# A change to a kernel

A Trainium2 kernel in raw Bass. Each change is traced through the code before it is run; then its result is given, and at the end why.

## The inputs

From the reference program:

~~~python
kernel_name = 'mk_seq_preln_d1_jaxref_r8_3b5cac'
_drawn_inputs = setup_inputs
def setup_inputs(seed: int=0):
    np.random.seed(seed)
    _w = jnp.asarray
    def _L0_attn_setup():
        import jax, jax.numpy as jnp
        import numpy as np
        B, T, C, H = (2, 256, 128, 16)
        D = C // H
        def _alibi_slopes(n_heads):
            return 2.0 ** (-(8.0 / n_heads) * jnp.arange(1, n_heads + 1, dtype=jnp.float32))
        key = jax.random.key(seed)
        k1, k2, k3 = jax.random.split(key, 3)
        return {'x': jax.random.normal(k1, (B, T, C), dtype=jnp.float32), 'w_attn': jax.random.normal(k2, (C, 3 * C), dtype=jnp.float32) * 0.02, 'b_attn': jnp.zeros((3 * C,), dtype=jnp.float32), 'w_proj': jax.random.normal(k3, (C, C), dtype=jnp.float32) * 0.02, 'b_proj': jnp.zeros((C,), dtype=jnp.float32)}
    _L0_attn_in = _L0_attn_setup()
    def _L0_ffn_setup():
        import jax, jax.numpy as jnp
        import numpy as np
        TEMPERATURE = 0.5
        CAPACITY_FACTOR = 1.25
        TOP_K = 1
        key = jax.random.key(seed)
        ks = jax.random.split(key, 5)
        B, S, D, H, E = (4, 256, 128, 256, 8)
        s = 0.02
        return {'x': jax.random.normal(ks[0], (B, S, D), jnp.float32), 'gate_w': jax.random.normal(ks[1], (E, D), jnp.float32) * s, 'gate_b': jnp.zeros((E,), jnp.float32), 'rms_w': jnp.ones((E,), jnp.float32), 'w1': jax.random.normal(ks[2], (E, D, H), jnp.float32) * s, 'b1': jnp.zeros((E, H), jnp.float32), 'w2': jax.random.normal(ks[3], (E, H, D), jnp.float32) * s, 'b2': jnp.zeros((E, D), jnp.float32)}
    _L0_ffn_in = _L0_ffn_setup()
    _d = {'L0_attn_x': _L0_attn_in['x'], 'L0_attn_w_attn': _L0_attn_in['w_attn'], 'L0_attn_b_attn': _L0_attn_in['b_attn'], 'L0_attn_w_proj': _L0_attn_in['w_proj'], 'L0_attn_b_proj': _L0_attn_in['b_proj'], 'L0_ffn_gate_w': _L0_ffn_in['gate_w'], 'L0_ffn_gate_b': _L0_ffn_in['gate_b'], 'L0_ffn_rms_w': _L0_ffn_in['rms_w'], 'L0_ffn_w1': _L0_ffn_in['w1'], 'L0_ffn_b1': _L0_ffn_in['b1'], 'L0_ffn_w2': _L0_ffn_in['w2'], 'L0_ffn_b2': _L0_ffn_in['b2']}
    _x0 = _d['L0_attn_x']
    _d['L0_attn_x'] = jax.random.normal(jax.random.fold_in(jax.random.key(seed), 1), (4, 512, 128), dtype=_x0.dtype)
    del _x0
    return _d
def setup_inputs(seed=0):
    import zlib
    import numpy as np
    out = dict(_drawn_inputs(seed))
    spreads = {'L0_attn_b_attn': (0.0, 0.392),
     'L0_attn_b_proj': (0.0, 0.1),
     'L0_ffn_gate_b': (0.0, 0.8),
     'L0_ffn_rms_w': (1.0, 0.6),
     'L0_ffn_b1': (0.0, 0.1),
     'L0_ffn_b2': (0.0, 0.1)}
    factors = {'L0_attn_w_attn': 4.022, 'L0_ffn_gate_w': 8.0}
    for name, (base, spread) in spreads.items():
        noise = np.random.default_rng([zlib.crc32(name.encode()), seed]).standard_normal(out[name].shape)
        drawn = base * np.exp(spread * noise) if base else spread * noise
        out[name] = jnp.asarray(drawn.astype(out[name].dtype))
    for name, factor in factors.items():
        out[name] = (out[name] * factor).astype(out[name].dtype)
    return out
~~~

## The kernel

This version passes the check below. Parts that the changes do not touch are left out, as marked.

~~~python
from contextlib import ExitStack
from concourse import mybir
ALU = mybir.AluOpType
ACT = mybir.ActivationFunctionType
AX = mybir.AxisListType
F32 = mybir.dt.float32
F32R = mybir.dt.float32r
BF16 = mybir.dt.bfloat16
I32 = mybir.dt.int32
P = 128
QUADS = 4
QR = P // QUADS
# ... lines 13 to 20 left out
V_BANKS, A_BANKS = 3, 3
# ... lines 22 to 24 left out
MAX_ROWS = MAX_D * ROW_D + CONST_TERM
C_IDENT, C_MASK, C_KEY, C_QUERY, C_QUAD, C_CORNER = 0, 128, 640, 1152, 1156, 1160
PLACES = 16
EARLY_PLAN = {
    "max": (-1, 0, 2, 3, 4, 5, 6, 8, 9, 9, 11), "take_max": (12,),
# ... lines 30 to 37 stand in the diff
    "exp": (4, 5, 6, 7, 8, 9, 10, 10, 13, 15), "pv": (12, 15), "pv_last": (0,),
}
STAGES = {
    "y_low": (2, 14, 0), "y_high": (0, 4, 1), "y_norm": (0, 5, 1), "attention": (0, 7, 1),
    "z_norm": (0, 13, 1), "z": (0, 15, 1), "logits": (2, 4, 1), "route": (3, 4, 1), "gates": (3, 15, 1),
# ... lines 43 to 49 stand in the diff
TILES = (5, 1, 5, 5)
LAST_TILES = (2, 2, 4)
FFN1_AT = (1, 1, 2, 2, 4)
FFN2_AT = (4, 7, 9, 11, 14)
FFN_TAIL_AT, LOGITS_TAIL_AT = 4, 8
# ... lines 55 to 62 stand in the diff
    D = C // H
    NT = w2.shape[1]
    E = (columns.shape[1] - NT - 2) // 2
    TB = T // P
    SETS = H // QUADS
# ... lines 68 to 70 left out
    UNITS = len(EXP_UNITS)
# ... lines 72 to 75 left out
    assert C == P and T == 512 and D == 8 and NT == 16
    MAX_UNITS = [(3, (0,)), (2, (0,)), (3, (1,)), (2, (1,)), (1, (0, 1)), (3, (2,)), (2, (2,)),
                 (3, (3,)), (2, (3,)), (1, (2, 3)), (0, (0, 1, 2, 3))]
    KEY_BLOCKS = [[0], [1, 3], [2]]
    KIND_AT = [0, 512, 1024]
    PCOLS = 1280
    with ExitStack() as ctx:
        def sb(name, shape, dt=F32):
            return ctx.enter_context(nc.sbuf_tensor(name, shape, dt))
        def bank(name):
            return ctx.enter_context(nc.psum_tensor(name, [P, 512], F32))
        def sem(name):
            return ctx.enter_context(nc.semaphore(name))
        cst = sb("cst", [P, C_QUAD + QUADS])
        ident = cst[:, C_IDENT:C_IDENT + P]
        zeros = sb("zeros", [P, T])
        ident_bf = sb("ident_bf", [P, P], BF16)
# ... lines 93 to 97 left out
        w1_hi = sb("w1_hi", [P, NT * P], F32R)
        w1_lo = sb("w1_lo", [P, NT * P], F32R)
        w2_sb = sb("w2_sb", [P, NT, C])
        cols_sb = sb("cols_sb", [P, 2 * E + NT + 2])
        gate_sb = cols_sb[:, 0:E]
        b2_cols = cols_sb[:, E:2 * E]
        b1_cols = cols_sb[:, 2 * E:2 * E + NT]
        bq = cols_sb[:, 2 * E + NT:2 * E + NT + 1]
        bk = cols_sb[:, 2 * E + NT + 1:2 * E + NT + 2]
        gate_parts = sb("gate_parts", [P, 2 * E], F32R)
        rows_sb = sb("rows_sb", [P, 2 * C + 2 * E])
        bv_rows = rows_sb[:, 0:C]
        b_proj_rows = rows_sb[:, C:2 * C]
# ... lines 111 to 116 stand in the diff
        rstd1 = sb("rstd1", [P, TB])
        xn = sb("xn", [P, TB, C])
        xT_hi = sb("xT_hi", [P, T], F32R)
        xT_lo = sb("xT_lo", [P, T], F32R)
        q_full = sb("q_full", [P, T])
        k_full = sb("k_full", [P, T])
        q_hi = sb("q_hi", [P, T], F32R)
        q_lo = sb("q_lo", [P, T], F32R)
        k_hi = sb("k_hi", [P, T], F32R)
        k_lo = sb("k_lo", [P, T], F32R)
        q_stack = [sb(f"q_stack{i}", [P, SETS, T], F32R) for i in range(2)]
        k_stack = sb("k_stack", [P, SETS, QUADS, T], F32R)
# ... lines 129 to 134 left out
        unused = sb("unused", [P, V_BANKS, T], BF16)
# ... lines 136 to 138 left out
        corner = probs[:, 1, 0, 0:T]
        y_raw = sb("y_raw", [P, 2, T])
        rden = sb("rden", [P, 2, TB * QUADS, 2])
        y_norm = sb("y_norm", [P, TB * C])
        yT = sb("yT", [P, T])
        x_res = sb("x_res", [P, TB, C])
        xb_res = sb("xb_res", [P, TB, C])
        x2 = [sb(f"x2_{i}", [P, TB, C]) for i in range(2)]
# ... lines 147 to 159 left out
        gate = [sb(f"gate{i}", [P, TB]) for i in range(2)]
        hidden = sb("hidden", [P, HB, T])
        w1_sb = hidden[:, 0:NT * P // T, :].rearrange("p n t -> p (n t)")
        x_next = hidden[:, NT * P // T, :].rearrange("p (n c) -> p n c", n=TB)
        ffn_T = sb("ffn_T", [P, T])
        result = sb("result", [P, TB, C])
        v_ring = [bank(f"v_ring{i}") for i in range(V_BANKS)]
        a_ring = [bank(f"a_ring{i}") for i in range(A_BANKS)]
        pv_bank = bank("pv_bank")
        ffn_bank = bank("ffn_bank")
# ... lines 170 to 177 left out
        rows_loaded = sem("rows_loaded")
# ... lines 179 to 183 left out
        first_q_loaded = sem("first_q_loaded")
# ... lines 185 to 187 left out
        stored = sem("stored")
        wa_split = sem("wa_split")
        w1_split = sem("w1_split")
        w2_split = sem("w2_split")
        hidden_split = sem("hidden_split")
        v_const = sem("v_const")
# ... lines 194 to 199 stand in the diff
        e_filled = sem("e_filled")
        e_freed = sem("e_freed")
        g_filled = sem("g_filled")
        g_freed = sem("g_freed")
        dve_step = sem("dve_step")
# ... lines 205 to 208 left out
        q_split = sem("q_split")
        k_split = sem("k_split")
# ... lines 211 to 231 left out
        ffn2_done = sem("ffn2_done")
        b2_ready = sem("b2_ready")
        ffn_evacuated = sem("ffn_evacuated")
        result_ready = sem("result_ready")
        x_view = x.rearrange("b (n p) c -> b p n c", p=P)
        out_view = out.rearrange("b (n p) c -> b p n c", p=P)
# ... lines 238 to 267 left out
        def send_q(queue, g, part, s, loaded):
            queue.dma_start(q_stack[0][g::ROW_Q, s, :].bitcast(F32), part[s::SETS, :].bitcast(F32)).then_inc(loaded, 16)
        def inverse_sqrt(engine, settle, y, src, scale, eps, v, t, fused=False):
# ... lines 271 to 284 left out
        def _(sp):
            def load_x(b):
                if b >= 1:
                    sp.wait_ge(xn_ready, b)
                sp.dma_start(x_in[:], x_view[b]).then_inc(x_loaded, 16)
            def load_x_next():
                sp.dma_start(x_next, x_view[1]).then_inc(x_next_loaded, 16)
            def load_residual(b):
                if b >= 1:
                    sp.wait_ge(xb_ready, b)
                sp.dma_start(x_res[:], x_view[b]).then_inc(xres_loaded, 16)
            def load_q(b):
                if b >= 2:
                    sp.wait_ge(e_filled, UNITS * SETS * (b - 1))
                    sp.dma_start(q_stack[b % 2][MAX_ROWS:MAX_ROWS + 2 * ROW_D - CONST_TERM:ROW_Q, :, :].bitcast(F32),
                                 zeros[0:2 * QUADS * SETS, :]).then_inc(q_loaded, 16)
                if b == 1:
                    sp.wait_ge(q_const, SETS * (b + 1))
                for g, part in ((0, 0), (1, 0), (2, 1)):
                    sp.wait_ge(q_split, 2 * b + part + 1)
                    sp.dma_start(q_stack[b % 2][g::ROW_Q, :, :].bitcast(F32),
                                 (q_hi, q_lo)[part][:].bitcast(F32)).then_inc(q_loaded, 16)
            def load_rest_of_q(sets):
                sp.wait_ge(q_split, 2)
                for s in sets:
                    for g, part in ((0, q_hi), (1, q_hi), (2, q_lo)):
                        send_q(sp, g, part, s, q_loaded)
            def load_k(b, half, quads=range(QUADS)):
                if b == 0:
                    sp.wait_ge(k_const, QUADS * (half + 1))
                else:
                    sp.wait_ge(e_filled, UNITS * (SETS * (b - 1) + 2 * half + 2))
                sp.wait_ge(k_split, 2 * b + 1)
                for q in quads:
                    for g in (0, 2):
                        send_k(sp, k_hi, half, g, q, k_loaded[half][q])
            def load_max(b, s):
                sp.wait_ge(m_ready, SETS * b + s + 1)
                send_max(sp, MAX_ROWS, m_hi, b, s)
                if (b, s) != (0, 0):
                    send_max(sp, MAX_ROWS + ROW_D, m_lo, b, s)
            def store(b):
                sp.wait_ge(result_ready, b + 1)
                sp.dma_start(out_view[b], result[:]).then_inc(stored, 16)
            load_x(0)
            sp.dma_start(cst[:, C_KEY:], consts[:, C_KEY:C_CORNER]).then_inc(cst_loaded, 16)
            sp.dma_start(w_attn_sb[:], w_attn).then_inc(wa_loaded, 16)
            sp.dma_start(corner, consts[:, C_CORNER:]).then_inc(corner_loaded, 16)
            sp.dma_start(cst[:, C_MASK:C_KEY], consts[:, C_MASK:C_KEY]).then_inc(mask_loaded, 16)
            sp.dma_start(cols_sb[:], columns).then_inc(rows_loaded, 16)
            sp.dma_start(rows_sb[:], rows.to_broadcast([P, rows.shape[1]])).then_inc(rows_loaded, 16)
            load_x_next()
            sp.dma_start(w1_sb[:], w1).then_inc(w1_loaded, 16)
            load_k(0, 0, [0])
            sp.wait_ge(q_const, SETS)
# ... lines 340 to 345 stand in the diff
            load_max(0, 0)
            for b in range(B):
                for s in range(SETS):
                    if s == 0 and b >= 1:
# ... lines 350 to 353 left out
                    if s == 1 and b >= 2:
                        store(b - 2)
# ... lines 356 to 359 left out
                        load_max(*next_set(b, s))
                    if b == 0 and s == 0:
                        load_rest_of_q((SETS - 1,))
                        load_residual(0)
# ... lines 364 to 371 stand in the diff
                pool.tensor_copy(hi, src).then_inc(done, 1)
                pool.wait_ge(done, step + 1)
                pool.tensor_tensor(lo, src, hi.bitcast(F32), ALU.subtract).then_inc(done, 1)
            def split_low(b, part):
                full, hi, lo, parts, loads, count = (
                    (k_full, k_hi, k_lo, k_split, k_low_loaded[0] + k_low_loaded[1], K_LOW_LOADS * b),
                    (q_full, q_hi, q_lo, q_split, [q_loaded], q_count(b)))[part]
                pool.wait_ge(parts, 2 * b + 1)
                if b >= 1:
                    for loaded in loads:
                        pool.wait_ge(loaded, count)
# ... lines 383 to 386 left out
            def load_k_low(b, half):
# ... lines 388 to 391 left out
                pool.wait_ge(k_split, 2 * b + 2)
# ... lines 393 to 395 left out
            def settle(ins):
                steps[0] += 1
                ins.then_inc(pool_step, 1)
                pool.wait_ge(pool_step, steps[0])
            def x_rstd(b):
                pool.wait_ge(x_stats_ready, b + 1)
                inverse_sqrt(pool, settle, rstd1[:], mv1[:, :, 1], 1.0, EPS_LN, var[:, 0, :], var[:, 1, :])
                pool.sem_inc(x_rstd_ready, 1)
            def z_rstd(b):
                pool.wait_ge(z_stats_ready, b + 1)
                inverse_sqrt(pool, settle, rstd2[:], mv2[:, :, 1], 1.0, EPS_LN, var[:, 0, :], var[:, 1, :])
                pool.sem_inc(z_rstd_ready, 1)
# ... lines 408 to 412 left out
            def norm_logits(b):
                pool.wait_ge(square_ready, b + 1)
                inverse_sqrt(pool, settle, inverse_rms[:], mean_square[:], 1.0 / E, EPS_F32, var[:, 0, :], var[:, 1, :])
                settle(pool.tensor_tensor(lg2[:], lg[:], inverse_rms[:].unsqueeze(2).to_broadcast([P, TB, E]), ALU.mult))
                pool.tensor_tensor(lg[:], lg2[:], rms_rows.unsqueeze(1).to_broadcast([P, TB, E]),
                                   ALU.mult).then_inc(logits_normed, 1)
            pool.memset(zeros[:], 0.0).then_inc(zeros_set, 1)
            pool.wait_ge(zeros_set, 1)
            pool.affine_select(out=ident, in_=zeros[:, 0:P], compare_op=ALU.not_equal, fill=1.0, base=0,
                               pattern=[[1, P]], channel_multiplier=-1).then_inc(ident_set, 1)
            pool.affine_select(out=ident_bf[:], in_=zeros[:, 0:P], compare_op=ALU.not_equal, fill=1.0, base=0,
# ... lines 424 to 429 stand in the diff
                set_ones(v_ones[0], e)
            load_k_low(0, 0)
            load_k_low(0, 1)
            settle(pool.memset(v_ones[1][:], 0.0))
            for e in range(2):
                set_ones(v_ones[1], e)
            def residual(b):
# ... lines 437 to 439 left out
                pool.tensor_tensor(xb_res[:], x_res[:], b_proj_rows.unsqueeze(1).to_broadcast([P, TB, C]),
                                   ALU.add).then_inc(xb_ready, 1)
            for b in range(B):
                for s in range(SETS):
                    if b == 0 and s == 0:
                        pool.wait_ge(w1_loaded, 16)
                        split(w1_sb[:], w1_hi[:], w1_lo[:], w1_split, 0)
                        pool.wait_ge(rows_loaded, 32)
# ... lines 448 to 469 left out
        def _(act):
# ... lines 471 to 474 left out
            def exp_unit(b, s, unit):
# ... lines 476 to 480 left out
                cols = 128 * sum(TB - j for j in KEY_BLOCKS[kind])
# ... lines 482 to 489 left out
            def gelu_tile(b, m):
                n = NT * b + m
                act.wait_ge(g_filled, n + 1)
                if b == 0 and m == 0:
                    act.wait_ge(rows_loaded, 32)
                    act.wait_ge(w1_split, 2)
                if n >= HB:
                    act.wait_ge(ffn2_done, n - HB + 1)
                act.activation(hidden[:, n % HB, :], a_bank()[:], ACT.Gelu,
                               bias=b1_cols[:, m:m + 1]).then_inc(g_freed, 1)
            def evacuate_ffn(b):
                act.wait_ge(ffn2_done, NT * (b + 1))
                if b == 0:
                    act.wait_ge(b2_ready, 1)
                else:
                    act.wait_ge(result_ready, b)
                act.activation(ffn_T[:], ffn_bank[:], ACT.Identity, bias=b2_sum[:, 0:1]).then_inc(ffn_evacuated, 1)
            def gate_exponentials(b):
                act.wait_ge(gate_in, b + 1)
                act.activation(lge[:], lg2[:], ACT.Exp, scale=2.0).then_inc(gate_exp, 1)
            def split_high(b, part):
                full, hi, ready, parts, loads, count = (
                    (k_full, k_hi, k_ready, k_split, k_loaded[0] + k_loaded[1], K_LOADS * b),
                    (q_full, q_hi, q_ready, q_split, [q_loaded], q_count(b)))[part]
                act.wait_ge(ready, b)
                if b >= 1:
# ... lines 516 to 521 stand in the diff
                                   bias=cst[:, C_QUERY + s:C_QUERY + s + 1]).then_inc(q_const, 1)
            def k_constants(half, quads):
                for q in quads:
                    act.activation(k_stack[:, 2 * half:2 * half + 2, q, :],
                                   cst[:, C_KEY:C_KEY + T].unsqueeze(1).to_broadcast([P, 2, T]),
                                   ACT.Copy, scale=cst[:, C_QUAD + q:C_QUAD + q + 1]).then_inc(k_const, 1)
            act.wait_ge(zeros_set, 1)
            act.activation(lge[:], zeros[:, 0:TB * E].rearrange("p (n e) -> p n e", n=TB), ACT.Exp)
            act.wait_ge(cst_loaded, 16)
            k_constants(0, (0, 1))
            act.wait_ge(wa_loaded, 16)
            act.activation(w_attn_hi[:], w_attn_sb[:], ACT.Copy).then_inc(wa_split, 1)
# ... lines 534 to 547 stand in the diff
            send_max(act, MAX_ROWS + ROW_D, m_lo, 0, 0)
            for b in range(B):
                for s in range(SETS):
                    if s == 1 and b >= 2:
                        evacuate_ffn(b - 2)
                    fb, tiles = chunk(b, s)
                    for i, m in enumerate(tiles):
# ... lines 555 to 557 left out
                    if s == 0 and b >= 1 and not tiles:
# ... lines 559 to 561 left out
                    for unit in range(UNITS):
                        exp_unit(b, s, unit)
                        for stage, of in due(SCALAR_STAGES, b, s, unit, B):
                            if stage == "gates":
                                gate_exponentials(of)
# ... lines 567 to 569 left out
                                split_high(of, 1)
            evacuate_pv(B - 1, 1)
            for m in range(sum(LAST_TILES), NT):
                gelu_tile(B - 2, m)
            for m in range(NT):
# ... lines 575 to 583 stand in the diff
            a_uses = []
            def v_bank():
                n = uses[0]
                uses[0] += 1
                if n >= V_BANKS:
                    pe.wait_ge(v_freed, n - V_BANKS + 1)
                return v_ring[n % V_BANKS]
            def a_bank(freed, count):
                n = len(a_uses)
                a_uses.append((freed, count))
# ... lines 594 to 596 left out
            def split_product(dst, lhs, rhs):
                pe.matmul(dst, lhs[0], rhs[0], start=True, stop=False)
                pe.matmul(dst, lhs[0], rhs[1], start=False, stop=False)
                return pe.matmul(dst, lhs[1], rhs[0], start=False, stop=True)
# ... lines 601 to 606 stand in the diff
                    pe.wait_ge(ident_set, 1)
                dst = v_bank()
                for n in range(TB):
                    last = pe.transpose(dst[:, n * P:(n + 1) * P], xn[:, n, :], ident)
                last.then_inc(v_filled, 1)
            def project_qk(b, part):
                pe.wait_ge(xT_ready, b + 1)
                if b == 0:
                    pe.wait_ge(wa_split, 2)
                cols = slice(part * C, (part + 1) * C)
                dst = v_bank()
                split_product(dst[:], (w_attn_hi[:, cols], w_attn_lo[:, cols]),
                              (xT_hi[:], xT_lo[:])).then_inc(v_filled, 1)
            def project_v(b):
                cols = slice(2 * C, 3 * C)
                dst = v_bank()
                for n in range(TB):
                    tok = slice(n * P, (n + 1) * P)
                    last = split_product(dst[:, tok], (xT_hi[:, tok], xT_lo[:, tok]),
                                         (w_attn_hi[:, cols], w_attn_lo[:, cols]))
                last.then_inc(v_filled, 1)
            def max_unit(b, s, k):
                if k == 0 and b < 2 and s == 0:
                    pe.wait_ge(q_const, SETS * (b + 1))
                if k == 0 and b == 0 and s % 2 == 0:
                    pe.wait_ge(k_const, QUADS * (s // 2 + 1))
                if k == 0 and b == 0 and s == 0:
                    pe.wait_ge(first_q_loaded, Q_LOADS)
# ... lines 635 to 642 left out
                cols = P * (n + 1)
                dst = v_bank()[:, 0:len(quads) * cols].rearrange("p (q t) -> p q t", t=cols)
                pe.matmul(dst, q_stack[b % 2][:, s, n * P:(n + 1) * P],
                          k_stack[:, s, quads[0]:quads[-1] + 1, 0:cols], start=True, stop=True).then_inc(v_filled, 1)
            def transpose_max(b, s):
                n = SETS * b + s
                pe.wait_ge(max_ready, n + 1)
                dst = v_bank()
                pe.transpose(dst[0:TB * QUADS, 0:P], row_max[:, n % 2, :], ident).then_inc(v_filled, 1)
            def exp_unit(b, s, k):
                n = SETS * b + s
                kind, quads = EXP_UNITS[k]
                if n == 0 and kind == 1:
                    pe.wait_ge(mask_ready, 2)
                if k == 0:
                    pe.wait_ge(m_loaded, 32 * (n + 1))
                dst = a_bank(e_freed, UNITS * n + k + 1)
                at = 0
                diagonals = []
                for q in quads:
                    for j in KEY_BLOCKS[kind]:
                        last = pe.matmul(dst[:, at:at + P * (TB - j)], k_stack[:, s, q, j * P:(j + 1) * P],
# ... lines 665 to 668 left out
                if kind == 0:
                    last.then_inc(e_filled, 1)
                    return
                blocks = len(diagonals)
                step = diagonals[-1]
# ... lines 674 to 676 left out
            def pv(b, s, kind):
# ... lines 678 to 691 left out
                for j in KEY_BLOCKS[kind]:
                    cols = P * (TB - j)
                    for q in range(QUADS):
                        last = pe.matmul(pv_bank[QR * q:QR * (q + 1), j * P:T], v_ones[b % 2][:, j, s, q, :],
# ... lines 696 to 699 left out
                if kind == KINDS - 1:
                    last.then_inc(pv_done, 1)
            def transpose_y(b, half):
                pe.wait_ge(pv_evacuated, 2 * b + half + 1)
                dst = v_bank()
                for n in range(TB):
                    last = pe.transpose(dst[:, n * P:(n + 1) * P], y_raw[:, half, n * P:(n + 1) * P], ident)
                last.then_inc(v_filled, 1)
            def transpose_y_norm(b):
                pe.wait_ge(y_norm_ready, 2 * (b + 1))
                dst = v_bank()
                for n in range(TB):
                    last = pe.transpose(dst[:, n * P:(n + 1) * P], y_norm[:, n * P:(n + 1) * P], ident)
                last.then_inc(v_filled, 1)
            def project_y(b):
# ... lines 715 to 717 left out
                dst = v_bank()
                for n in range(TB):
                    last = pe.matmul(dst[:, n * P:(n + 1) * P], yT[:, n * P:(n + 1) * P], w_proj_sb[:],
                                     start=True, stop=True)
                last.then_inc(v_filled, 1)
            def transpose_z(b):
                pe.wait_ge(z_ready, b + 1)
                dst = v_bank()
                for n in range(TB):
                    last = pe.transpose(dst[:, n * P:(n + 1) * P], z[:, n, :], ident)
                last.then_inc(v_filled, 1)
            def logits(b):
# ... lines 730 to 732 left out
                dst = v_bank()
                for n in range(TB):
# ... lines 735 to 737 left out
                    last = pe.matmul(sums, zT_lo[:, tok], gate_parts[:], start=False, stop=True)
                last.then_inc(v_filled, 1)
            def ffn1(b, m):
# ... lines 741 to 743 left out
                dst = a_bank(g_freed, n + 1)
                cols = slice(m * P, (m + 1) * P)
                split_product(dst[:], (w1_hi[:, cols], w1_lo[:, cols]), (zT_hi[:], zT_lo[:])).then_inc(g_filled, 1)
            def ffn2(b, m):
# ... lines 748 to 751 left out
                if b >= 1 and m == 0:
                    pe.wait_ge(ffn_evacuated, b)
                pe.matmul(ffn_bank[:], w2_sb[:, m, :], hidden[:, n % HB, :], start=(m == 0),
                          stop=(m == NT - 1)).then_inc(ffn2_done, 1)
            def ffn2_tail(m):
# ... lines 757 to 760 left out
                if m == 0:
                    pe.wait_ge(w2_split, 2)
                    pe.wait_ge(ffn_evacuated, b)
                pe.wait_ge(hidden_split, m + 1)
                cols, i = slice(m * C, (m + 1) * C), m % SPLIT_RING
                pe.matmul(ffn_bank[:], w2_hi[:, cols], hidden_hi[:, i, :], start=(m == 0), stop=False)
                pe.matmul(ffn_bank[:], w2_hi[:, cols], hidden_lo[:, i, :], start=False, stop=False)
                pe.matmul(ffn_bank[:], w2_lo[:, cols], hidden_hi[:, i, :], start=False,
                          stop=False).then_inc(ffn2_done, 1)
            def transpose_ffn(b):
                pe.wait_ge(ffn_evacuated, b + 1)
                dst = v_bank()
                for n in range(TB):
                    last = pe.transpose(dst[:, n * P:(n + 1) * P], ffn_T[:, n * P:(n + 1) * P], ident)
                last.then_inc(v_filled, 1)
            def side(b, s, k):
                for stage, of in due(STAGES, b, s, k, B):
# ... lines 778 to 793 left out
                    if stage == "q":
                        project_qk(of, 0)
                    if stage == "k":
                        project_qk(of, 1)
                    if stage == "v":
                        project_v(of)
                fb, tiles = chunk(b, s)
                for m, at in zip(tiles, FFN1_AT):
                    if k == at:
                        ffn1(fb, m)
                for m, at in zip(tiles, FFN2_AT):
                    if k == at:
                        ffn2(fb, m)
            pe.wait_ge(warm_set, 1)
            idle_products(18)
            transpose_x(0)
            idle_products(3)
# ... lines 811 to 823 stand in the diff
                        max_unit(*unit)
            for b in range(B):
                for s in range(SETS):
                    n = SETS * b + s
                    for k in range(PLACES):
# ... lines 829 to 831 left out
                        if planned(b, s, k, "take_max") and next_set(b, s)[0] < B:
                            transpose_max(*next_set(b, s))
                        for unit in planned(b, s, k, "exp"):
                            exp_unit(b, s, unit)
                        for kind in planned(b, s, k, "pv"):
                            pv(b, s, kind)
                        if planned(b, s, k, "pv_last") and n >= 1:
                            pv((n - 1) // SETS, (n - 1) % SETS, KINDS - 1)
            pv(B - 1, SETS - 1, KINDS - 1)
            tiles = range(sum(LAST_TILES), NT)
            for i, m in enumerate(tiles):
# ... lines 843 to 851 left out
            ffn2(B - 2, NT - 2)
            transpose_z(B - 1)
            ffn2(B - 2, NT - 1)
            for m in range(NT + FFN2_LAG):
                if m < NT:
                    ffn1(B - 1, m)
                if m == FFN_TAIL_AT:
                    transpose_ffn(B - 2)
                if m >= FFN2_LAG:
# ... lines 861 to 867 stand in the diff
            steps = [0]
            def v_bank():
                uses[0] += 1
                dve.wait_ge(v_filled, uses[0])
                return v_ring[(uses[0] - 1) % V_BANKS]
            def settle(ins):
                steps[0] += 1
                ins.then_inc(dve_step, 1)
                dve.wait_ge(dve_step, steps[0])
            def split(src, hi, lo, freed, ready):
                settle(dve.tensor_copy(hi, src))
                settle(dve.tensor_tensor(lo, src, hi.bitcast(F32), ALU.subtract))
                dve.sem_inc(freed, 1)
                dve.sem_inc(ready, 1)
            def statistics(src, stats, mv, ready):
                for n in range(TB):
                    ins = dve.bn_stats(stats[:, n, :], src[:, n, :])
                settle(ins)
                for n in range(TB):
                    ins = dve.bn_aggr(mv[:, n, :], stats[:, n, :])
                ins.then_inc(ready, 1)
            def normalise(src, mv, rstd, dst, ready):
                for n in range(TB):
                    ins = dve.tensor_scalar(dst[:, n, :], src[:, n, :], mv[:, n, 0:1], rstd[:, n:n + 1],
                                            ALU.subtract, ALU.mult)
                ins.then_inc(ready, 1)
# ... lines 894 to 901 left out
            def root_x(b):
                dve.wait_ge(x_stats_ready, b + 1)
                inverse_sqrt(dve, settle, rstd1[:], mv1[:, :, 1], 1.0, EPS_LN, rt[:, 0, :], rt[:, 1, :], fused=True)
                dve.sem_inc(x_rstd_ready, 1)
            def root_z(b):
                dve.wait_ge(z_stats_ready, b + 1)
                inverse_sqrt(dve, settle, rstd2[:], mv2[:, :, 1], 1.0, EPS_LN, rt[:, 0, :], rt[:, 1, :], fused=True)
                dve.sem_inc(z_rstd_ready, 1)
            def normalise_x(b):
                dve.wait_ge(x_stats_ready, b + 1)
                dve.wait_ge(x_rstd_ready, b + 1)
                if b >= 1:
                    dve.wait_ge(xT_ready, b)
                normalise(x_next if b == 1 else x_in, mv1, rstd1, xn, xn_ready)
            def normalise_z(b):
                dve.wait_ge(z_stats_ready, b + 1)
                dve.wait_ge(z_rstd_ready, b + 1)
                normalise(x2[b % 2], mv2, rstd2, z, z_ready)
            def take_xT(b):
                bank_ = v_bank()
                split(bank_[:], xT_hi[:], xT_lo[:], v_freed, xT_ready)
            def take_q(b):
                bank_ = v_bank()
                dve.wait_ge(q_split, 2 * b)
                settle(dve.tensor_scalar(q_full[:], bank_[:], bq, float(D) ** -0.5, ALU.add, ALU.mult))
                dve.sem_inc(v_freed, 1)
                dve.sem_inc(q_ready, 1)
# ... lines 929 to 945 stand in the diff
                dve.tensor_tensor(w_attn_lo[:], w_attn_sb[:], w_attn_hi[:].bitcast(F32),
                                  ALU.subtract).then_inc(wa_split, 1)
            def take_k(b):
                bank_ = v_bank()
                dve.wait_ge(k_split, 2 * b)
                settle(dve.tensor_scalar(k_full[:], bank_[:], bk, None, ALU.add))
                dve.sem_inc(v_freed, 1)
                dve.sem_inc(k_ready, 1)
            def take_v(b):
                bank_ = v_bank()
                if b < 2:
                    dve.wait_ge(v_const, 2 * (b + 1))
                else:
                    dve.wait_ge(pv_done, SETS * (b - 1))
                for s in range(SETS):
                    at = 8 * (s % 2)
                    src = bank_[:].rearrange("p (n q s i) -> p n q s i", n=TB, q=QUADS, s=SETS)[:, :, :, s, :]
                    bias = bv_rows.rearrange("p (a q s i) -> p a q s i", a=1, q=QUADS, s=SETS)[:, :, :, s, :]
                    ins = dve.tensor_tensor(v_ones[b % 2][:, :, s, :, at:at + D], src,
                                            bias.to_broadcast([P, TB, QUADS, D]), ALU.add)
                settle(ins)
                dve.sem_inc(v_freed, 1)
                dve.sem_inc(v_ready, 1)
            def max_unit(b, s, k):
                n = SETS * b + s
                t, quads = MAX_UNITS[k]
                bank_ = v_bank()
                cols = P * (t + 1)
                for i, q in enumerate(quads):
                    at = i * cols
                    ins = dve.tensor_tensor_reduce(unused[:, (uses[0] - 1) % V_BANKS, at:at + cols],
# ... lines 977 to 980 left out
                ins.then_inc(v_freed, 1)
                if k == len(MAX_UNITS) - 1:
                    dve.wait_ge(v_freed, uses[0])
                    dve.sem_inc(max_ready, 1)
            def take_max(b, s):
                n = SETS * b + s
                bank_ = v_bank()
# ... lines 988 to 993 left out
                dve.sem_inc(v_freed, 1)
                dve.sem_inc(m_ready, 1)
            def take_y(b, half):
                bank_ = v_bank()
                rows = bank_[:].rearrange("p (g r) -> p g r", r=QR)
                settle(dve.reciprocal(rden[:, half, :, :], rows[:, :, 16::8]))
                dst = y_norm[:].rearrange("p (g h e i) -> p g h e i", h=2, e=2, i=D)[:, :, half, :, :]
                settle(dve.tensor_tensor(dst, rows[:, :, 0:16].rearrange("p g (e i) -> p g e i", e=2),
                                         rden[:, half, :, :].unsqueeze(3).to_broadcast([P, TB * QUADS, 2, D]), ALU.mult))
                dve.sem_inc(v_freed, 1)
                dve.sem_inc(y_norm_ready, 1)
            def take_yT(b):
                bank_ = v_bank()
                settle(dve.tensor_copy(yT[:], bank_[:]))
                dve.sem_inc(v_freed, 1)
                dve.sem_inc(yT_ready, 1)
            def take_attention(b):
                bank_ = v_bank()
                dve.wait_ge(xb_ready, b + 1)
                settle(dve.tensor_tensor(x2[b % 2][:], bank_[:].rearrange("p (n c) -> p n c", n=TB), xb_res[:], ALU.add))
                dve.sem_inc(v_freed, 1)
                dve.sem_inc(x2_ready, 1)
                statistics(x2[b % 2], stats2, mv2, z_stats_ready)
            def take_zT(b):
                bank_ = v_bank()
                if b >= 1:
                    dve.wait_ge(g_filled, NT * b)
                split(bank_[:], zT_hi[:], zT_lo[:], v_freed, zT_ready)
            def take_logits(b):
                bank_ = v_bank()
# ... lines 1024 to 1027 left out
                dve.sem_inc(v_freed, 1)
                settle(dve.tensor_tensor(lg2[:], lg[:], lg[:], ALU.mult))
                dve.tensor_reduce(mean_square[:], lg2[:], AX.X, ALU.add).then_inc(square_ready, 1)
# ... lines 1031 to 1042 left out
            def take_ffn(b):
                bank_ = v_bank()
                if b >= 1:
                    dve.wait_ge(stored, 16 * b)
                for n in range(TB):
                    ins = dve.scalar_tensor_tensor(out=result[:, n, :], in0=bank_[:, n * P:(n + 1) * P],
                                                   scalar=gate[b % 2][:, n:n + 1], in1=x2[b % 2][:, n, :],
                                                   op0=ALU.mult, op1=ALU.add)
                settle(ins)
                dve.sem_inc(v_freed, 1)
                dve.sem_inc(result_ready, 1)
            def split_hidden(m):
# ... lines 1055 to 1058 left out
                if m >= SPLIT_RING:
                    dve.wait_ge(ffn2_done, n - SPLIT_RING + 1)
# ... lines 1061 to 1063 left out
            def side(b, s, k):
                for stage, of in due(STAGES, b, s, k, B):
# ... lines 1066 to 1083 left out
                    if stage == "ffn":
                        take_ffn(of)
                    if stage == "b2" and of == 0:
                        dve.tensor_reduce(b2_sum[:], b2_cols, AX.X, ALU.add).then_inc(b2_ready, 1)
                    if stage == "x_stats":
                        take_x(of)
                    if stage == "x_norm":
                        normalise_x(of)
                    if stage == "x":
                        take_xT(of)
                    if stage == "q":
                        take_q(of)
                    if stage == "k":
                        take_k(of)
                    if stage == "v":
                        take_v(of)
# ... lines 1100 to 1102 left out
            normalise_x(0)
            low_weights()
            take_xT(0)
            take_x(1)
# ... lines 1107 to 1121 stand in the diff
                        max_unit(*unit)
            for b in range(B):
                for s in range(SETS):
                    for k in range(PLACES):
# ... lines 1126 to 1128 left out
                        if planned(b, s, k, "take_max") and next_set(b, s)[0] < B:
                            take_max(*next_set(b, s))
# ... lines 1131 to 1136 left out
            for m in range(SPLIT_TILES):
                split_hidden(m)
                if m == FFN_TAIL_AT - 1:
                    take_ffn(B - 2)
                if m == LOGITS_TAIL_AT - 1:
# ... lines 1142 to 1148 stand in the diff
    c = np.zeros((P, C_CORNER + T), np.float32)
    c[:, C_IDENT:C_IDENT + P] = np.eye(P)
    c[:, C_MASK + T - P:C_MASK + T] = np.where(np.arange(P)[None, :] > np.arange(P)[:, None], MASKED, 0.0)
    slopes = (2.0 ** (-(8.0 / H) * np.arange(1, H + 1))).astype(np.float32)
    high = (slopes.view(np.uint32) & np.uint32(0xFFFFF000)).view(np.float32)
    for q in range(QUADS):
        heads = slice(QUADS * q, QUADS * q + SETS)
        alibi = [ROW_D * d + ROW_Q * q + CONST_TERM for d in range(ALIBI_D, MAX_D)]
        maxima = [ROW_D * d + ROW_Q * q + CONST_TERM for d in range(MAX_D, 8)]
        c[alibi, C_KEY:C_KEY + T] = np.arange(T)
        c[maxima, C_KEY:C_KEY + T] = 1.0
# ... lines 1160 to 1172 left out
def kernel(**inputs):
# ... lines 1174 to 1178 left out
    E, C, F = w1.shape
# ... lines 1180 to 1200 left out
~~~

## The check

Each version is built for the chip and then run in the instruction-level simulator with its race detector on. The run must end, and the outputs must be finite and agree with the reference within bounds. A version can fail by a data race, a semaphore race, a deadlock, NaN or inf, wrong values, a read of memory that it has not written, or a refusal by the build. The simulator fills memory that was never written with NaN and refuses most reads of bytes that still belong to an earlier tile.

## Change 1, to the kernel above

~~~diff
--- before.py
+++ after.py
@@ -30,8 +30,8 @@
     "exp": (4, 4, 5, 6, 8, 8, 9, 11, 12, 14), "pv": (11, 15), "pv_last": (0,),
 }
 FIRST_PLAN = {
-    "max": (-1, -1, -1, -1, -1, -1, 0, 1, 2, 3, 4), "take_max": (6,),
-    "exp": (0, 1, 2, 3, 4, 5, 6, 7, 9, 10), "pv": (9, 12), "pv_last": (0,),
+    "max": (-1, -1, -1, -1, 0, 1, 2, 3, 4, 5, 6), "take_max": (8,),
+    "exp": (0, 0, 1, 2, 3, 4, 5, 6, 7, 9), "pv": (9, 12), "pv_last": (0,),
 }
 LATER_PLAN = {
     "max": (-1, -1, 2, 3, 4, 5, 6, 7, 9, 10, 11), "take_max": (13,),
@@ -43,7 +43,7 @@
     "ffn": (1, 14, 2), "x_stats": (0, 15, -1), "x_norm": (1, 7, -1), "x": (1, 10, -1), "k": (1, 12, -1),
     "q": (1, 15, -1), "v": (1, 14, -1), "b2": (2, 15, 0),
 }
-AHEAD = ("x_stats", "x_norm", "x", "k", "q", "v")
+AHEAD = {"x_norm": (0, 9), "x": (0, 13), "k": (1, 2), "v": (1, 6), "q": (1, 9)}
 SCALAR_STAGES = {
     "k_high": (1, 7, -1), "q_high": (1, 9, -1), "gates": (3, 6, 1),
 }
@@ -55,8 +55,8 @@
 SPLIT_TILES, SPLIT_RING, FFN2_LAG = 14, 4, 3
 def due(stages, b, s, k, batches):
     return [(name, b - behind) for name, (step, place, behind) in stages.items()
-            if (s, k) == (step, place) and 0 <= b - behind < batches
-            and not (name in AHEAD and b - behind == 1)]
+            if 0 <= b - behind < batches and not (name == "x_stats" and b - behind == 1)
+            and (s, k) == (AHEAD.get(name, (step, place)) if b - behind == 1 else (step, place))]
 def block_kernel(nc, x, w_attn, w_proj, w1, w2, columns, rows, consts, out):
     B, T, C = x.shape
     H = 16
@@ -111,6 +111,7 @@
         gate_b_rows = rows_sb[:, 2 * C:2 * C + E]
         rms_rows = rows_sb[:, 2 * C + E:2 * C + 2 * E]
         b2_sum = sb("b2_sum", [P, 1])
+        bq_scaled = sb("bq_scaled", [P, 1])
         x_in = sb("x_in", [P, TB, C])
         stats1 = sb("stats1", [P, TB, 6])
         mv1 = sb("mv1", [P, TB, 2])
@@ -194,6 +195,7 @@
         zeros_set = sem("zeros_set")
         mask_ready = sem("mask_ready")
         q_const = sem("q_const")
+        bias_scaled = sem("bias_scaled")
         k_const = sem("k_const")
         v_filled = sem("v_filled")
         v_freed = sem("v_freed")
@@ -340,6 +342,8 @@
             sp.wait_ge(q_split, 1)
             send_q(sp, 0, q_hi, 0, first_q_loaded)
             send_q(sp, 1, q_hi, 0, first_q_loaded)
+            sp.wait_ge(q_split, 2)
+            send_q(sp, 2, q_lo, 0, first_q_loaded)
             load_k(0, 0, [3])
             load_rest_of_q((1, 2))
             load_k(0, 1)
@@ -364,8 +368,11 @@
                         sp.dma_start(w_proj_sb[:], w_proj).then_inc(wp_loaded, 16)
                         sp.dma_start(w2_sb[:], w2).then_inc(w2_loaded, 16)
             store(B - 2)
-            store(B - 1)
-            sp.wait_ge(stored, 16 * B)
+            for h in range(2):
+                tiles = slice(h * TB // 2, (h + 1) * TB // 2)
+                sp.wait_ge(result_ready, B + h)
+                sp.dma_start(out_view[B - 1][:, tiles, :], result[:, tiles, :]).then_inc(stored, 16)
+            sp.wait_ge(stored, 16 * (B + 1))
         @block.gpsimd
         def _(pool):
             def split(src, hi, lo, done, step):
@@ -424,6 +431,8 @@
                                pattern=[[1, P]], channel_multiplier=-1).then_inc(mask_ready, 1)
             pool.affine_select(out=score_mask[:], in_=zeros[:, 0:P], compare_op=ALU.is_ge, fill=MASKED_SCORE, base=0,
                                pattern=[[1, P]], channel_multiplier=-1).then_inc(mask_ready, 1)
+            pool.wait_ge(rows_loaded, 32)
+            pool.tensor_scalar(bq_scaled[:], bq, float(D) ** -0.5, None, ALU.mult).then_inc(bias_scaled, 1)
             pool.wait_ge(xT_ready, 1)
             settle(pool.memset(v_ones[0][:], 0.0))
             for e in range(2):
@@ -516,6 +525,14 @@
                     for loaded in loads:
                         act.wait_ge(loaded, count)
                 act.activation(hi[:], full[:], ACT.Copy).then_inc(parts, 1)
+            def first_high_parts():
+                act.wait_ge(rows_loaded, 32)
+                act.wait_ge(v_filled, 2)
+                act.activation(k_hi[:], v_ring[1][:], ACT.Identity, bias=bk).then_inc(k_split, 1)
+                act.wait_ge(bias_scaled, 1)
+                act.wait_ge(v_filled, 3)
+                act.activation(q_hi[:], v_ring[2][:], ACT.Identity, bias=bq_scaled[:, 0:1],
+                               scale=float(D) ** -0.5).then_inc(q_split, 1)
             def q_constants(i):
                 for s in range(SETS):
                     act.activation(q_stack[i][:, s, :], corner, ACT.Identity,
@@ -534,14 +551,12 @@
             k_constants(0, (2, 3))
             act.wait_ge(corner_loaded, 16)
             q_constants(0)
+            first_high_parts()
             act.wait_ge(k_const, QUADS)
             act.wait_ge(k_split, 1)
             for q in (1, 2):
                 for g in (0, 2):
                     send_k(act, k_hi, 0, g, q, k_loaded[0][q])
-            act.wait_ge(q_const, SETS)
-            act.wait_ge(q_split, 2)
-            send_q(act, 2, q_lo, 0, first_q_loaded)
             k_constants(1, range(QUADS))
             q_constants(1)
             act.wait_ge(m_ready, 1)
@@ -575,9 +590,13 @@
                 gelu_tile(B - 1, m)
                 if m == 1:
                     evacuate_ffn(B - 2)
-                if m == NT - 3:
-                    gate_exponentials(B - 1)
-            evacuate_ffn(B - 1)
+            gate_exponentials(B - 1)
+            act.wait_ge(ffn2_done, NT * B)
+            act.wait_ge(result_ready, B - 1)
+            for h in range(2):
+                cols = slice(h * T // 2, (h + 1) * T // 2)
+                act.activation(ffn_T[:, cols], ffn_bank[:, cols], ACT.Identity,
+                               bias=b2_sum[:, 0:1]).then_inc(ffn_evacuated, 1)
         @block.tensor
         def _(pe):
             uses = [0]
@@ -601,6 +620,10 @@
             def idle_products(count):
                 for _ in range(count):
                     pe.matmul(ffn_bank[:], unused[:, 0, 0:P], unused[:, 0, :], start=True, stop=True)
+            def idle_units(count):
+                for _ in range(count):
+                    pe.matmul(ffn_bank[:], ident_bf[:], ident_bf[:].unsqueeze(1).to_broadcast([P, TB, P]),
+                              start=True, stop=True)
             def transpose_x(b):
                 pe.wait_ge(xn_ready, b + 1)
                 if b == 0:
@@ -811,13 +834,13 @@
             project_qk(0, 1)
             project_qk(0, 0)
             project_v(0)
-            transpose_x(1)
+            idle_products(16)
+            pe.wait_ge(mask_ready, 1)
             for k in range(len(MAX_UNITS)):
                 max_unit(0, 0, k)
+                idle_units(1)
+            idle_units(2)
             transpose_max(0, 0)
-            project_qk(1, 1)
-            project_qk(1, 0)
-            project_v(1)
             for k in range(PLACES):
                 for unit in maxima_due(-1, k):
                     if unit[1] == 1:
@@ -861,7 +884,12 @@
                     ffn2_tail(m - FFN2_LAG)
                 if m == LOGITS_TAIL_AT:
                     logits(B - 1)
-            transpose_ffn(B - 1)
+            for h in range(2):
+                pe.wait_ge(ffn_evacuated, B + h)
+                dst = v_bank()
+                for n in range(h * TB // 2, (h + 1) * TB // 2):
+                    last = pe.transpose(dst[:, n * P:(n + 1) * P], ffn_T[:, n * P:(n + 1) * P], ident)
+                last.then_inc(v_filled, 1)
         @block.vector
         def _(dve):
             uses = [0]
@@ -929,17 +957,15 @@
             def first_parts():
                 dve.wait_ge(rows_loaded, 32)
                 bank_ = v_bank()
-                settle(dve.tensor_scalar(k_hi[:], bank_[:], bk, None, ALU.add))
-                dve.sem_inc(k_split, 1)
+                dve.wait_ge(k_split, 1)
                 settle(dve.scalar_tensor_tensor(out=k_lo[:], in0=bank_[:], scalar=bk, in1=k_hi[:].bitcast(F32),
                                                 op0=ALU.add, op1=ALU.subtract))
                 dve.sem_inc(k_split, 1)
                 dve.sem_inc(v_freed, 1)
                 bank_ = v_bank()
+                dve.wait_ge(q_split, 1)
                 settle(dve.tensor_scalar(q_full[:], bank_[:], bq, float(D) ** -0.5, ALU.add, ALU.mult))
                 dve.sem_inc(v_freed, 1)
-                dve.tensor_copy(q_hi[:], q_full[:]).then_inc(q_split, 1)
-                dve.wait_ge(q_split, 1)
                 dve.tensor_tensor(q_lo[:], q_full[:], q_hi[:].bitcast(F32), ALU.subtract).then_inc(q_split, 1)
             def low_weights():
                 dve.wait_ge(wa_split, 1)
@@ -1107,15 +1133,10 @@
             first_parts()
             take_v(0)
             root_x(1)
-            normalise_x(1)
-            take_xT(1)
             dve.wait_ge(mask_loaded, 16)
             for k in range(len(MAX_UNITS)):
                 max_unit(0, 0, k)
             take_max(0, 0)
-            take_k(1)
-            take_q(1)
-            take_v(1)
             for k in range(PLACES):
                 for unit in maxima_due(-1, k):
                     if unit[1] == 1:
@@ -1142,7 +1163,14 @@
                     take_logits(B - 1)
             route(B - 1)
             take_gates(B - 1)
-            take_ffn(B - 1)
+            dve.wait_ge(stored, 16 * (B - 1))
+            for h in range(2):
+                bank_ = v_bank()
+                for n in range(h * TB // 2, (h + 1) * TB // 2):
+                    ins = dve.scalar_tensor_tensor(out=result[:, n, :], in0=bank_[:, n * P:(n + 1) * P],
+                                                   scalar=gate[(B - 1) % 2][:, n:n + 1], in1=x2[(B - 1) % 2][:, n, :],
+                                                   op0=ALU.mult, op1=ALU.add)
+                ins.then_inc(result_ready, 1)
 def constants(H, T):
     import numpy as np
     SETS = H // QUADS
~~~

### Trace

1. Hunks in order.
- `FIRST_PLAN`: places of max, take_max and exp.
- `AHEAD`/`due`: batch 1's x_norm, x, k, v, q become stages at (0,9), (0,13), (1,2), (1,6), (1,9).
- New buffer `bq_scaled` [P,1] and semaphore `bias_scaled`.
- SP: third `send_q` arrives from ACT; the last store splits in two, with `stored` at 16*(B+1).
- Pool: `rows_loaded` wait, then `tensor_scalar` into `bq_scaled`.
- ACT: `first_high_parts` reads `v_ring[1]` and `v_ring[2]`, writes `k_hi` and `q_hi`; its `send_q` goes.
- ACT tail: gate exponentials later, ffn evacuation in halves.
- PE: `idle_units` on `ffn_bank`; startup loses batch 1; last transpose in halves.
- DVE: `first_parts` keeps only the low parts; batch 1's normalise, xT, k, q and v leave startup; last `take_ffn` in halves.

2. Which bank holds k and q? PE's uses are `transpose_x(0)` = 0 (ring 0), `project_qk(0, 1)` = 1 (ring 1), `project_qk(0, 0)` = 2 (ring 2), `project_v(0)` = 3 (ring 0, after `v_freed` 1). `v_filled` reaches 2 after k and 3 after q, so both ACT waits match their banks. Only PE increments `v_filled`.

3. Can ACT and DVE read one bank at once? DVE waits `k_split` 1 before reading ring 1 and `q_split` 1 before ring 2, and each is incremented by the ACT instruction that reads that bank. When DVE is on ring 1 ACT may be on ring 2, another bank. PE reuses ring 1 at use 4 with `v_freed >= 2`, which DVE posts after its `k_lo`, itself after ACT. Use 5 needs `v_freed >= 3`, posted after `q_full` settles. The Trainium skill makes reads against reads of one bank collide too; here semaphores separate them.

4. Values. `k_hi` = bank + bk rounded, `k_lo` = bank + bk − k_hi. `q_hi` = bank*s + bq*s, while `q_full` = (bank + bq)*s; `q_lo` is `q_full − q_hi`, so their sum restores `q_full` whichever way the high part rounds. The skill gives ACTIVATE as func(scale*in+bias), which fits. `bk` is loaded under `rows_loaded` 32, the full sum of both DMAs. `bq_scaled` is written by Pool after the same wait and ACT waits `bias_scaled`. Pool's operands are in SBUF only.

5. Startup cycle? ACT waits on PE (`v_filled` 2). PE needs `wa_split` 2, the ACT part of which precedes and the DVE part of which is in `low_weights()`, before `first_parts()`. DVE needs `k_split` 1 from ACT. Pool's new line waits only on SP loads issued before any SP wait. The chain is acyclic.

6. The removed ACT waits `q_const` SETS and `q_split` 2 went with its `send_q`. SP has `sp.wait_ge(q_const, SETS)` before its sends and now `q_split` 2. Three sends of 16 still feed `first_q_loaded`. ACT's later rewrite of `q_hi` waits `q_ready`, which DVE posts in `take_q(1)`, after its `q_lo` read and after max units that PE began once `first_q_loaded` was full.

7. `idle_products(16)` reads `unused`, and DVE's `max_unit` writes `unused`. A race? DVE first waits `v_filled` 5, from PE's `max_unit(0,0,0)`, queued behind all 16; the Trainium skill says MATMULs complete in program order. After that only `ident_bf` is read. `pe.wait_ge(mask_ready, 1)`: the lines between the `ident_bf` select and the first shown increment are partly left out; Pool posts two increments in order and the first shown belongs to a select with that same pattern, ahead of the `score_mask` one. `ffn_bank` is written only by PE here and the first real product has `start=(m == 0)`.

8. Shape question: `ffn_bank[:]` is [P,512] while the moving operand is [P,4,128]. Both have 512 elements per partition and fit one bank; `max_unit` reshapes its destination to match. Whether the builder demands equal dims is not shown; a small residual risk.

9. Ring order of the moved batch 1 work. Both engines' startup is x, k, q, v, eleven maxima, take_max, then the -1 maxima; equal. Stages come from the same `due(STAGES, ...)` on both engines, so x at (0,13), k (1,2), v (1,6), q (1,9) pair up. At b=0, of=1 each fires once; at b=1, of=2 uses the old place. `x_stats` of 1 stays skipped because `take_x(1)` remains in startup.

10. Does deferral leave stale data? `mv1` and `rstd1` hold batch 1 until (0,9); the next statistics come at b=1, (0,15). `x_next` sits in `hidden`; a gelu write there needs `g_filled`, which needs batch 0's zT, taken on DVE at b=1, after `normalise_x(1)`. `take_xT(1)` overwrites xT after PE's `transpose_x(1)`, queued behind `project_v(0)`. `take_v(1)` waits `v_const` 4.

11. Deadlock with ACT? `k_high` of 1 comes after exp unit 7 of s=1 and `q_high` after unit 9. If the early plan printed first governs s=1, units 7 and 9 are issued at places 11 and 14, after PE's k (2) and q (9). Even if another printed plan applies, PE at place 9 can wait only for exp frees ACT gives before unit 9's stage: in FIRST_PLAN unit 9 itself is at place 9, and the q product needs no ACT step behind `q_high`. SP's loads of batch 1 q still wait the same `q_split` 3, whose place on ACT is unchanged. The selector is left out.

12. `FIRST_PLAN`: last max at 6 precedes take_max at 8; exps come no later than before, so pv at 9 and 12 still follow their units.

13. Tail. `ffn_evacuated` is B−1 before; halves make it B and B+1, matching `B + h`. Half 0 covers columns 0:256, tiles 0 and 1, which PE transposes. The two v uses N, N+1 need `v_freed` N−2 and N−1; DVE has freed all N earlier ones, so omitting the last two frees is harmless. `ffn_T` is rewritten after `result_ready` B−1, i.e. batch B−2's transposes consumed.

14. DVE waits `stored` 16*(B−1), all earlier stores, before writing `result`. `result_ready` becomes B then B+1; SP stores tiles 0:2 while DVE writes 2:4, disjoint. Final count is (B−1)+2 = B+1 stores.

15. `gate_exponentials(B - 1)` now follows gelu 15. DVE's `split_hidden` loop precedes `route` and `take_gates`, so no gelu or split awaits `gate_exp`; evacuation still follows it, as before.

16. No fault was found. The riskiest new access is ACT's read of `v_ring[1]` beside DVE, closed by `dve.wait_ge(k_split, 1)`; the idle unit's operand shape is the remaining doubt. The version is expected to pass.

Verdict before the run: it passes the check (chance of passing: 86 in 100).

### Result

The version passed the check. It also gave the right result on a Trainium2 chip.

## Why change 1 passed

A near version failed with a data race:

~~~text
PsumBankConflict: PSUM bank conflict (core 0): DVE READ(v_ring2) and the earlier Activation READ(v_ring2) both use PSUM bank 2, partitions 0-31, and nothing orders them: the earlier instruction is Activation instruction #12 and engine DVE is only synchronized with Activation instructions through #11.
Prior Instruction I-716 : ACT Activation wait:S[v_filled]>=3 out=[dt.float32r@q_hi_set:[[512, 128], [1, 512]]] in=[dt.float32@v_ring2_set:[[512, 128], [1, 512]], dt.float32@bq_scaled_set:[[1, 128], [1, 1]], 0.3535533905932738, 0] func=ActivationFunctionType.Identity  update:S[q_split]++1
[cut]
~~~

From that version to this one:

~~~diff
--- before.py
+++ after.py
@@ -621,4 +621,8 @@
                 for _ in range(count):
                     pe.matmul(ffn_bank[:], unused[:, 0, 0:P], unused[:, 0, :], start=True, stop=True)
+            def idle_units(count):
+                for _ in range(count):
+                    pe.matmul(ffn_bank[:], ident_bf[:], ident_bf[:].unsqueeze(1).to_broadcast([P, TB, P]),
+                              start=True, stop=True)
             def transpose_x(b):
                 pe.wait_ge(xn_ready, b + 1)
@@ -832,7 +836,9 @@
             project_v(0)
             idle_products(16)
+            pe.wait_ge(mask_ready, 1)
             for k in range(len(MAX_UNITS)):
                 max_unit(0, 0, k)
-                idle_products(1)
+                idle_units(1)
+            idle_units(2)
             transpose_max(0, 0)
             for k in range(PLACES):
@@ -958,6 +964,6 @@
                 dve.sem_inc(v_freed, 1)
                 bank_ = v_bank()
+                dve.wait_ge(q_split, 1)
                 settle(dve.tensor_scalar(q_full[:], bank_[:], bq, float(D) ** -0.5, ALU.add, ALU.mult))
-                dve.wait_ge(q_split, 1)
                 dve.sem_inc(v_freed, 1)
                 dve.tensor_tensor(q_lo[:], q_full[:], q_hi[:].bitcast(F32), ALU.subtract).then_inc(q_split, 1)
~~~

The riskiest place is `v_ring[2]`, which two engines now read. ACT reads it in `first_high_parts` to write `q_hi`; DVE reads it in `first_parts` to write `q_full`. Both become ready on the same event, `v_filled` at 3, so that semaphore orders them against PE and not against each other. In the passing version `dve.wait_ge(q_split, 1)` stands before the `tensor_scalar` that reads the bank. `q_split` is incremented by the ACT instruction doing the read, so ACT has finished first. `dve.wait_ge(k_split, 1)` does the same for `v_ring[1]`.

The near version had that same `q_split` wait one line later, after the settled read. Its message names I-716, the ACT read of `v_ring2` that updates `q_split`, and says DVE was synchronized only through Activation instruction #11, while I-716 is #12. The DVE instruction's text is cut; it is likely the `q_full` `tensor_scalar`.

The deciding rule is in the Trainium skill's PSUM page and in the message: two engines must not access one bank and quadrant together, two reads included. On a chip the skill reports an error and wrong data for such overlaps; no chip run of the near version is shown.

The trace in hindsight. The forecast was right. Step 3 decided it: it asked whether ACT and DVE can read one bank at once and closed it with `k_split` 1 and `q_split` 1, the second being the wait that the near version placed too late.

Step 7 is false where it says the lines "between the ident_bf select and the first shown increment are partly left out". The printed `out=ident_bf[:]` line is followed directly by the first line of the Pool hunk, so `then_inc(mask_ready, 1)` is the `ident_bf` select's own increment, and `pe.wait_ge(mask_ready, 1)` covers it exactly.

The pass settles step 8's doubt on the [P,4,128] operand against `ffn_bank[:]`. Step 11 partly rested on the left-out plan selector; the run shows no deadlock.

To carry over. When a change lets a second engine read a PSUM bank and quadrant that another engine already reads, check that a wait that shows the first read complete (here one on the first reader's own completion increment) stands before the second read; such a wait placed after it, or only a shared wait on the producer, leaves the two reads unordered.
